# A change to a kernel

A Trainium2 kernel in raw Bass. Each change is traced through the code before it is run; then its result is given, and at the end why.

## The inputs

From the reference program:

~~~python
kernel_name = 'mk_xattn_ffn_d2_seqx_r4_f7cc3b'
~~~

The reference program's inputs, by name, type and shape:

~~~text
x: float32 [4, 512, 256]
ctx_1024: float32 [4, 512, 256]
mask_1x1xSxS_fk0: float32 [1, 1, 512, 512]
mask_Bx1x1xS_ff1: float32 [4, 1, 1, 512]
L0_xattn_wq1: float32 [256, 256]
L0_xattn_bq1: float32 [256]
L0_xattn_wk1: float32 [256, 256]
L0_xattn_bk1: float32 [256]
L0_xattn_wv1: float32 [256, 256]
L0_xattn_bv1: float32 [256]
L0_xattn_wo1: float32 [256, 256]
L0_xattn_bo1: float32 [256]
L0_xattn_wq2: float32 [256, 256]
L0_xattn_bq2: float32 [256]
L0_xattn_wk2: float32 [256, 256]
L0_xattn_bk2: float32 [256]
L0_xattn_wv2: float32 [256, 256]
L0_xattn_bv2: float32 [256]
L0_xattn_wo2: float32 [256, 256]
L0_xattn_bo2: float32 [256]
L0_xattn_w_ff1: float32 [256, 1024]
L0_xattn_b_ff1: float32 [1024]
L0_xattn_w_ff2: float32 [1024, 256]
L0_xattn_b_ff2: float32 [256]
L0_xattn_g1: float32 [256]
L0_xattn_be1: float32 [256]
L0_xattn_g2: float32 [256]
L0_xattn_be2: float32 [256]
L0_xattn_g3: float32 [256]
L0_xattn_be3: float32 [256]
L0_ffn_weight_q: int8 [256, 256]
L0_ffn_weight_scale: float32 [256]
L0_ffn_bias: float32 [256]
L1_xattn_wq_w: float32 [256, 256]
L1_xattn_wq_b: float32 [256]
L1_xattn_wk_w: float32 [256, 256]
L1_xattn_wk_b: float32 [256]
L1_xattn_wv_w: float32 [256, 256]
L1_xattn_wv_b: float32 [256]
L1_xattn_dense_w: float32 [256, 256]
L1_xattn_dense_b: float32 [256]
L1_ffn_router_w: float32 [16, 256]
L1_ffn_gate_up_w: float32 [16, 256, 512]
L1_ffn_down_w: float32 [16, 256, 256]
L1_ffn_shared_gate_w: float32 [512, 256]
L1_ffn_shared_up_w: float32 [512, 256]
L1_ffn_shared_down_w: float32 [256, 512]
~~~

## The kernel

This version passes the check below. Parts that the changes do not touch are left out, as marked.

~~~python
import itertools
from contextlib import ExitStack
import concourse.bass as bass
from concourse import mybir
ALU = mybir.AluOpType
ACT = mybir.ActivationFunctionType
AX = mybir.AxisListType
F32 = mybir.dt.float32
BF16 = mybir.dt.bfloat16
I8 = mybir.dt.int8
I32 = mybir.dt.int32
U32 = mybir.dt.uint32
B, S, D, H = 4, 512, 256, 16
DEPTH = D // H
P = 128
# ... lines 16 to 19 left out
NE, EH = 16, 256
# ... lines 21 to 32 left out
MAGIC = 1.5 * 2.0 ** 23
CAST = 1.0 / DEPTH ** 0.5
NEG = -1.0e9 / CAST
TT = B * QT
HT = SH // P
TOPK = 2
TILES = 2 * B * S // P + NE - 1
SLOTS = B * S
NOWHERE = 4.0 * SLOTS
# ... lines 42 to 69 left out
def batch_order():
# ... lines 71 to 105 left out
    for n, first in enumerate(START):
# ... lines 107 to 195 left out
        if a == 2:
# ... lines 197 to 208 left out
            if n == NB - 1:
                for m, step in enumerate((1.5, 2.5, 3.75, 5.5)):
                    place(e + step, ("gate", 0, m), ("up", 0, m))
                for m, step in enumerate((1.75, 2.75, 4, 6)):
                    place(e + step, ("swish", 0, m))
# ... lines 214 to 261 left out
def jobs_read(kind, *at):
    read_by_act = {"hT": "turn", "aT": "attT", "relu": "ff1", "swish": "gate"}
# ... lines 264 to 282 left out
SLOT = {name: i for i, name in enumerate(IN_BANK_S)}
JOB = {name: j for j, name in enumerate(job for op in ORDER for job in jobs_done(*op))}
READ = {}
for _engine in ("act", "dve"):
    for _op in ORDER:
        if jobs_read(*_op)[0] == _engine:
            for _job in jobs_read(*_op)[1]:
                READ[_job] = (_engine, 1 + sum(e == _engine for e, _ in READ.values()))
BANK, PAST = {}, {}
_free, _last = list(range(NM)), {}
for _op in ORDER:
    for _job in jobs_made(*_op):
        assert _free, _op
        BANK[_job] = _free.pop(0)
        PAST[_job] = _last.get(BANK[_job])
        _last[BANK[_job]] = _job
    for _job in jobs_read(*_op)[1]:
        _free.append(BANK[_job])
PART = {op[1:]: j for j, op in enumerate(op for op in ORDER if op[0] == "cut")}
def build(nc, x, ctxT, am, amT, pmrow, pmcol, wqkv, wo, bqk, brow, bff1, wff1, wff2, wi8,
          routerT, gate_up, down, sgT, suT, sdT, out):
    t_scr = nc.dram_tensor("t_scr", [B, S, D], F32, kind="Internal").ap()
    tag_scr = nc.dram_tensor("tag_scr", [NE * SLOTS, 2], F32, kind="Internal").ap()
    stack_scr = nc.dram_tensor("stack_scr", [NB, 2, H, DEPTH, NPAIR, S], BF16, kind="Internal").ap()
    lasting = ExitStack()
    def held(name, shape, dt):
        return lasting.enter_context(nc.sbuf_tensor(name, shape, dt))
    cnt = held("cnt", [P, NE], F32)
    identf = held("identf", [P, P], F32)
    acc = held("acc", [P, TT, D], F32)
    tags = held("tags", [P, TT, 2, 2], F32)
# ... lines 314 to 320 stand in the diff
    with ExitStack() as phase:
        def sb(name, shape, dt):
            return phase.enter_context(nc.sbuf_tensor(name, shape, dt))
        def sbs(name, shape, dt, count=B):
            return [sb(f"{name}{p}", shape, dt) for p in range(count)]
        def sem(name):
            return phase.enter_context(nc.semaphore(name))
        def sems(name, count=B):
            return [sem(f"{name}{p}") for p in range(count)]
        identb = sb("identb", [P, P], BF16)
        blank = sb("blank", [P, 2 * KD * DEPTH], F32)
        w_qkv = sb("w_qkv", [P, ATT, 3, KD, D], F32)
        w_o = sb("w_o", [P, ATT, KD, D], F32)
        w_i8 = sb("w_i8", [P, KD * D // 4], I32)
        w_i8b = sb("w_i8b", [P, KD, D], BF16)
        w_router = sb("w_router", [P, KD, NE], F32)
        b_qk = sb("b_qk", [P, ATT, 2, KD], F32)
        b_ff1 = sb("b_ff1", [P, FT], F32)
        NROW = 15
        b_row = sb("b_row", [P, NROW, D], F32)
        BV, BO, BFF2, GAIN, BETA, I8S, I8B = 0, 3, 6, 7, 10, 13, 14
        minus_half = sb("minus_half", [P, QT], F32)
        minus_magic = sb("minus_magic", [P, 1], F32)
        warm = sb("warm", [P, 1], F32)
        iota_e = sb("iota_e", [P, NE], F32)
        ones_b = sb("ones_b", [P, P], BF16)
        before = sb("before", [P, P], BF16)
        R = [acc[:, p * QT:(p + 1) * QT, :] for p in range(B)]
        T = sbs("T", [P, QT, D], F32)
        hT = sbs("hT", [P, KD, S], F32, EARLY_SHARED) + hT_last
# ... lines 351 to 380 left out
        lg = sb("lg", [P, QT, NE], F32)
        top = sb("top", [P, QT, 8], F32)
        topi = sb("topi", [P, QT, 8], U32)
        gate_e = sbs("gate_e", [P, QT, 2], F32)
        sel = sbs("sel", [P, 2, QT, NE], F32, 2)
        both = sbs("both", [P, QT, NE], BF16, 2)
        ranks = sb("ranks", [P, QT, NE], F32)
        route = sbs("route1", [P, QT, 4], F32)
        slotf = sb("slotf", [P, QT, 2], F32)
        bank = [phase.enter_context(nc.psum_tensor(f"bank{i}", [P, 512], F32)) for i in range(8)]
# ... lines 391 to 393 left out
        consts_pool = sem("consts_pool")
# ... lines 395 to 453 left out
        with nc.Block() as block:
            @block.sync
            def _(sp):
# ... lines 457 to 538 left out
                def turned(p):
                    sp.wait_ge(hn_ready[p], NORMS)
                    sp.dma_start(t_scr[p].rearrange("(t p) n -> p t n", p=P), T[p][:, :, :]).then_inc(row_out, 16)
                def shared_weights():
                    read_done(sp, ("ff2", B - 1, 1))
                    for i, w in enumerate((sgT, suT)):
                        sp.dma_start(s_gu[:, i, :, :], w.rearrange("(k p) n -> p k n", p=P)).then_inc(shared_in, 16)
                    sp.dma_start(s_dn, sdT.rearrange("(k p) n -> p k n", p=P)).then_inc(shared_in, 16)
                for kind, *at in ORDER:
# ... lines 548 to 555 left out
                    elif kind == "ones":
                        sp.wait_ge(consts_pool, 8)
# ... lines 558 to 567 left out
                    elif kind == "blank":
                        sp.wait_ge(consts_pool, 10)
                        sp.dma_start(tag_scr.rearrange("(p q) c -> p (q c)", p=P)
                                     .rearrange("p (q c) -> p q c", c=2 * KD * DEPTH),
                                     blank[:, :].unsqueeze(1)
                                     .broadcast_to([P, NE * SLOTS // P // (KD * DEPTH), 2 * KD * DEPTH]))\
                            .then_inc(blanked, 16)
                    elif kind == "shared":
                        shared_weights()
                    elif kind == "ctx":
                        context(*at)
                    elif kind == "cut":
                        parts_out(*at)
                    elif kind == "load":
                        load(*at)
                    elif kind == "tiles" and at[1] == 1:
                        maxima(at[0])
                    elif kind == "logits":
                        turned(*at)
                sp.wait_ge(row_out, 16 * B)
            @block.gpsimd
            def _(pool):
                pool.memset(identf[:, :], 0.0).then_inc(consts_pool, 1)
                pool.memset(identb[:, :], 0.0).then_inc(consts_pool, 1)
                pool.wait_ge(consts_pool, 2)
                for m in (identf, identb):
                    pool.affine_select(out=m[:, :], in_=m[:, :], compare_op=ALU.not_equal, fill=1.0, base=0,
                                       pattern=[[-1, P]], channel_multiplier=1).then_inc(consts_pool, 1)
                pool.iota(iota_e[:, :], [[1, NE]], base=0, channel_multiplier=0,
                          allow_small_or_imprecise_dtypes=True).then_inc(consts_pool, 1)
                pool.memset(minus_half[:, :], -0.5).then_inc(consts_pool, 1)
                pool.memset(minus_magic[:, :], -MAGIC).then_inc(consts_pool, 1)
                pool.memset(ones_b[:, :], 1.0).then_inc(consts_pool, 1)
                pool.wait_ge(consts_pool, 8)
                pool.affine_select(out=before[:, :], in_=ones_b[:, :], compare_op=ALU.is_gt, fill=0.0, base=0,
                                   pattern=[[1, P]], channel_multiplier=-1).then_inc(consts_pool, 1)
# ... lines 604 to 609 stand in the diff
                    ins.then_inc(pchain, 1)
                    pool.wait_ge(pchain, links[0])
                def root(p, i):
                    pool.wait_ge(ve_ready[p], i + 1)
                    pool.tensor_scalar(shift[p][:, :], mv[p][:, :, 0], -1.0, 0.0, ALU.mult, ALU.add)
                    link(pool.tensor_scalar(rstd[p][:, :], mv[p][:, :, 1], 1e-6 if i in (1, 2, 3) else 1e-5, 0.0,
                                            ALU.add, ALU.add))
                    link(pool.tensor_tensor(rstd[p][:, :], rstd[p][:, :], minus_half[:, :], ALU.pow))
                    pool.tensor_tensor(shift[p][:, :], shift[p][:, :], rstd[p][:, :], ALU.mult)\
                        .then_inc(rstd_ready[p], 1)
                def cut(n, what, m):
                    j = PART[(n, what, m)]
                    if j == 1:
                        return
                    s, r = parts[:, j % 2, :, :], rest[:, j % 2, :]
                    read_done(pool, ("col", n, what, m))
                    link(pool.tensor_scalar(s[:, 1, :], r, 1.0, 0.0, ALU.mult, ALU.add))
                    pool.tensor_tensor(s[:, 2, :], r, s[:, 1, :], ALU.subtract).then_inc(part_ready, 1)
                def minus(i):
                    pool.wait_ge(neg_ready, i + 1)
                    if i >= 2:
                        pool.wait_ge(rows_in[i % 2], 48 * (i // 2))
                    r = neg[:, i % 2, :]
                    link(pool.tensor_scalar(MR[:, i % 2, 0, :], r, 1.0, 0.0, ALU.mult, ALU.add))
                    link(pool.tensor_tensor(r, r, MR[:, i % 2, 0, :], ALU.subtract))
                    link(pool.tensor_scalar(MR[:, i % 2, 1, :], r, 1.0, 0.0, ALU.mult, ALU.add))
                    pool.tensor_tensor(MR[:, i % 2, 2, :], r, MR[:, i % 2, 1, :], ALU.subtract)\
                        .then_inc(mr_ready, 1)
                def norm(p, t):
                    pool.wait_ge(hn_ready[p], 4)
                    if (p, t) == (0, 0):
                        pool.wait_ge(late_in, LATE)
                    link(pool.tensor_tensor(T[p][:, t, :], T[p][:, t, :], b_row[:, GAIN + 2, :], ALU.mult))
                    pool.tensor_tensor(T[p][:, t, :], T[p][:, t, :], b_row[:, BETA + 2, :], ALU.add)\
                        .then_inc(norm_ready, 1)
                def quantise(p):
                    pool.wait_ge(xrec_ready, p + 1)
                    for t in range(QT):
                        ins = pool.tensor_scalar(T[p][:, t, :], T[p][:, t, :], xrec[:, t:t + 1], MAGIC,
                                                 ALU.mult, ALU.add)
                    ins.then_inc(grid_ready, 1)
                def step_of(p):
                    pool.wait_ge(amax_ready, p + 1)
                    pool.tensor_scalar(xscale[p][:, :], amax[:, :], 1e-6, 1.0 / 127.0, ALU.max, ALU.mult)\
                        .then_inc(xscale_ready, 1)
                def masks(p, i, t):
                    if t == 0:
# ... lines 657 to 659 left out
                        link(pool.tensor_scalar(col, col, -1.0, 0.0, ALU.mult, ALU.add))
                    m = mb[p % 2][:, QT * i + t, :]
                    if i == 0:
                        link(pool.tensor_tensor(m, m, pm_row[:, :], ALU.mult))
                        ins = pool.tensor_scalar(m, m, 1.0, NEG, ALU.add, ALU.mult)
                        if t == QT - 1:
                            ins.then_inc(mask_ready[0], 1)
                    else:
                        link(pool.tensor_scalar(m, m, pm_col[p][:, t:t + 1], 1.0, ALU.mult, ALU.add))
                        pool.tensor_scalar(m, m, NEG, 0.0, ALU.mult, ALU.add).then_inc(mask_ready[1], 1)
                def affine(p, i, half):
# ... lines 671 to 674 left out
                    for op, row_of in ((ALU.mult, GAIN), (ALU.add, BETA)):
                        ins = pool.tensor_tensor(rows, rows, b_row[:, row_of + i - 1, :].unsqueeze(1)
                                                 .broadcast_to([P, 2, D]), op)
                        if op is ALU.mult:
# ... lines 679 to 694 left out
                def dispatch(p, t):
                    pool.wait_ge(route_ready[p], 1)
                    pool.wait_ge(blanked, 16)
                    for k in range(2):
                        pool.indirect_dma_start(tag_scr, bass.IndirectOffsetOnAxis(slot[:, p * QT + t, k:k + 1], 0),
# ... lines 700 to 722 left out
            def _(act):
# ... lines 724 to 769 left out
                act.wait_ge(consts_pool, 8)
                act.activation(warm[:, :], ones_b[:, 0:1], ACT.Exp)
                act.wait_ge(early_in, EARLY)
                for kind, *at in ORDER:
# ... lines 774 to 798 left out
                    elif kind == "swish":
# ... lines 800 to 803 left out
                        read(("gate", p, m), (swish[:, i % 2, :],), ACT.Silu)
# ... lines 805 to 810 left out
            def _(pe):
# ... lines 812 to 815 left out
                def turn(kind, src, *at):
                    kd = at[-1]
                    m = bank_free((kind, *at))
                    for t in range(QT):
                        ins = pe.transpose(m[:, t * P:(t + 1) * P], src[:, t, kd * P:(kd + 1) * P], identf[:, :])
# ... lines 821 to 828 left out
                def tokens(name, half, src, w, nk, which=(0, 1), ks=None):
                    b = bank_free(name)
                    for i in which:
# ... lines 832 to 835 left out
                    if which[-1] == 1 and k == nk - 1:
# ... lines 837 to 844 left out
                def score_bank(*name):
                    slot = SLOT[name]
                    if slot >= NS:
                        kind, i = IN_BANK_S[slot - NS]
# ... lines 849 to 854 left out
                    return bankS[slot % NS][:, :]
# ... lines 856 to 866 left out
                def score_t(u, j):
# ... lines 868 to 883 left out
                    if on_pe:
                        if g == 0:
                            pe.wait_ge(mask_ready[1], QT * n + kt + 1)
                        pe.matmul(bankT[e % NT][:, :], identf[:, :], mb[n % 2][:, QT + kt, :],
# ... lines 888 to 909 left out
                def maxima_turned(i):
                    m = score_bank("max", i)
                    pe.wait_ge(s_read, (i + 1) * HG * QT)
                    pe.transpose(m[0:HG * QT, 0:P], Mx[:, i % 2, :, :].rearrange("p h t -> p (h t)"),
                                 identf[:, :]).then_inc(max_full, 1)
                def output_turned(i):
                    m = score_bank("oT", i)
                    pe.wait_ge(o_read, i + 1)
                    for t in range(QT):
                        ins = pe.transpose(m[:, t * P:(t + 1) * P],
                                           oT[:, i % 2, t * P:(t + 1) * P], identf[:, :])
                    ins.then_inc(out_full, 1)
                pe.wait_ge(consts_pool, 9)
                for i in range(WARM):
                    pe.matmul(bankT[0][:, 0:P], identf[:, :], identf[:, :], start=True, stop=True)
                pe.wait_ge(early_in, EARLY)
                for kind, *at in ORDER:
# ... lines 927 to 967 left out
                    elif kind in ("gate", "up"):
# ... lines 969 to 971 left out
                        columns((kind, *at), s_gu[:, ("gate", "up").index(kind), :, :], hT[p], at[1])
                    elif kind == "down":
                        read_done(pe, ("up", p, HT - 1))
                        tokens(("down", *at[0:2]), at[1], hid[p], s_dn, HT, (at[2],))
# ... lines 976 to 987 left out
                    elif kind == "logits":
                        read_done(pe, ("turn", p, NORMS - 1, KD - 1))
                        m = bank_free(("logits", p))
                        for t in range(QT):
                            for kd in range(KD):
                                ins = pe.matmul(m[:, t * NE:(t + 1) * NE], hT[p][:, kd, t * P:(t + 1) * P],
                                                w_router[:, kd, :], start=(kd == 0), stop=(kd == KD - 1))
                        ins.then_inc(m_full, 1)
                    elif kind == "rank":
                        m = bank_free(("rank", p))
                        pe.wait_ge(both_ready[p], 1)
                        for t in range(QT + 1):
                            for e in range(min(t + 1, QT)):
                                ins = pe.matmul(m[:, t * NE:(t + 1) * NE], (before if e == t else ones_b)[:, :],
# ... lines 1002 to 1004 left out
            def _(dve):
                links = [0]
                def link(ins):
                    links[0] += 1
                    ins.then_inc(chain, 1)
                    dve.wait_ge(chain, links[0])
# ... lines 1011 to 1033 left out
                def largest(p):
                    dve.wait_ge(hn_ready[p], 5)
                    dve.tensor_reduce(amax[:, :], T[p][:, :, :], AX.X, ALU.max, apply_absolute_value=True)\
# ... lines 1037 to 1042 left out
                def clamp(p):
                    dve.wait_ge(grid_ready, p + 1)
                    dve.tensor_scalar(T[p][:, :, :], T[p][:, :, :], MAGIC + 127.0, MAGIC - 128.0, ALU.min, ALU.max)\
                        .then_inc(clamped, 1)
                def first_mask():
                    dve.wait_ge(pm_in[0], 32)
                    link(dve.tensor_scalar(pm_row[:, :], pm_row[:, :], -1.0, None, ALU.mult))
                    dve.wait_ge(mask_in[0][0], 16)
                    for qt in range(QT):
                        m = mb[0][:, qt, :]
                        link(dve.tensor_tensor(m, m, pm_row[:, :], ALU.mult))
                        ins = dve.tensor_scalar(m, m, 1.0, NEG, ALU.add, ALU.mult)
                    ins.then_inc(mask_ready[0], 1)
                def cut(n, what, m):
# ... lines 1057 to 1060 left out
                    left(dve.scalar_tensor_tensor(out=rest[:, j % 2, :], in0=bank_of(("col", n, what, m))[:, :],
                                                  scalar=b_qk[:, n // B, "qk".index(what), m:m + 1],
                                                  in1=parts[:, j % 2, 0, :], op0=ALU.add, op1=ALU.subtract),
                         ("col", n, what, m))
                    if j == 1:
# ... lines 1066 to 1069 left out
                        dve.tensor_tensor(s[:, 2, :], r, s[:, 1, :], ALU.subtract).then_inc(part_ready, 1)
# ... lines 1071 to 1082 left out
                def maximum(v, qt):
# ... lines 1084 to 1096 left out
                    else:
                        dve.tensor_reduce(dst, b, AX.X, ALU.max).then_inc(s_read, 1)
# ... lines 1099 to 1101 left out
                    if g == 0 and j == 0:
                        dve.wait_ge(mask_ready[1], QT * n + u % QT + 1)
                    if u >= NP_ and j == 0:
                        dve.wait_ge(av_done, u - NP_ + 1)
                    dve.wait_ge(t_full, e + 1)
                    dve.tensor_tensor(prob[:, u % NP_, j, :], bankT[e % NT][:, :], mb[n % 2][:, QT + u % QT, :],
                                      ALU.add).then_inc(t_masked, 1)
                def tiles(u, j):
                    if 0 <= u < ALL and ON_DVE[u * HG + j]:
                        masked(u, j)
                    if u + LEAD < ALL:
                        maximum(u + LEAD, j)
                def merge(i):
                    n, g = GROUPS[i]
                    dve.wait_ge(out_full, i + 1)
                    m = bankS[SLOT["oT", i] % NS][:, :].rearrange("p (t h c) -> p t h c", t=QT, h=HG)
                    link(dve.reciprocal(rsum[:, i % 2, :, :], m[:, :, :, DEPTH]))
                    o = T[n % B][:, :, g * HG * DEPTH:(g + 1) * HG * DEPTH]
                    ins = dve.tensor_tensor(o.rearrange("p t (h c) -> p t h c", h=HG), m[:, :, :, 0:DEPTH],
                                            rsum[:, i % 2, :, :].unsqueeze(3).broadcast_to([P, QT, HG, DEPTH]),
                                            ALU.mult)
                    ins.then_inc(merged, 1)
                def add(kind, at, src, dst, half):
                    m = bank_of((kind, at, half))
                    left(dve.tensor_tensor(dst[:, 2 * half:2 * half + 2, :],
                                           m[:, :].rearrange("p (t n) -> p t n", t=2),
                                           src[:, 2 * half:2 * half + 2, :], ALU.add), (kind, at, half))
                    read_done(dve, (kind, at, half))
                def blanks():
                    dve.memset(cnt[:, :], 0.0)
# ... lines 1132 to 1137 stand in the diff
                    read_done(dve, ("gate", p, m))
                    left(dve.tensor_tensor(hid[p][:, m, :], bank_of(("up", p, m))[:, :], e, ALU.mult), ("up", p, m))
                for kind, *at in ORDER:
                    p = at[0] % B
                    if kind == "tiles":
                        tiles(*at)
                    elif kind == "stats":
                        statistics(*at)
                        if at == [0, 0, 1]:
                            blanks()
                            dve.wait_ge(early_in, EARLY)
                    elif kind == "fill" and at == [0, 0, 0]:
                        first_mask()
                    elif kind == "xrec":
                        shares(*at)
                    elif kind == "clamp":
                        clamp(*at)
                    elif kind == "apply":
                        if at == [0, 4, 0]:
                            dve.wait_ge(rows_first, 48)
                            dve.tensor_copy(w_i8b[:, :, :].rearrange("p k n -> p (k n)"), w_i8[:, :].bitcast(I8))
                    elif kind == "amax":
                        largest(*at)
                    elif kind == "merge":
                        merge(*at)
                    elif kind == "cut":
                        cut(*at)
                    elif kind == "val":
                        take_values(*at)
                    elif kind == "add":
# ... lines 1168 to 1182 left out
                    elif kind == "i8add":
                        half = at[1]
                        m = bank_of(("i8", p, half))
                        for i in range(2):
                            t = 2 * half + i
                            ins = dve.scalar_tensor_tensor(out=T[p][:, t, :], in0=m[:, i * D:(i + 1) * D],
                                                           scalar=xscale[p][:, t:t + 1], in1=b_row[:, I8S, :],
                                                           op0=ALU.mult, op1=ALU.mult)
# ... lines 1191 to 1195 left out
                    elif kind == "top":
                        m = bank_of(("logits", p))
                        left(dve.tensor_copy(lg[:, :, :].rearrange("p t e -> p (t e)"), m[:, 0:QT * NE]),
# ... lines 1199 to 1202 left out
                        else:
                            dve.wait_ge(consts_pool, 9)
                        for t in range(QT):
                            ins = dve.max(top[:, t, :], lg[:, t, :])
                        ins.then_inc(top_ready[p], 1)
                        dve.wait_ge(top_ready[p], 1)
                        for t in range(QT):
                            ins = dve.max_index(topi[:, t, :], top[:, t, :], lg[:, t, :])
                        link(ins)
                        link(dve.tensor_copy(route[p][:, :, 0:2], topi[:, :, 0:2]))
                        for t in range(QT):
                            for k in range(2):
                                ins = dve.tensor_scalar(sel[p % 2][:, k, t, :], iota_e[:, :], route[p][:, t, k:k + 1],
                                                        None, ALU.is_equal)
                        link(ins)
                        dve.tensor_tensor(both[p % 2][:, :, :], sel[p % 2][:, 0, :, :], sel[p % 2][:, 1, :, :],
                                          ALU.add).then_inc(both_ready[p], 1)
                    elif kind == "route":
                        dve.wait_ge(gate_sem[p], 1)
                        link(dve.tensor_scalar(gate_e[p][:, :, :], gate_e[p][:, :, :], 1.0, None, ALU.add))
                        dve.reciprocal(tags[:, p * QT:(p + 1) * QT, :, 1], gate_e[p][:, :, :])
                        m = bank_of(("rank", p))[:, 0:(QT + 1) * NE].rearrange("p (t e) -> p t e", e=NE)
                        link(dve.tensor_tensor(ranks[:, :, :], m[:, 0:QT, :],
                                               cnt[:, :].unsqueeze(1).broadcast_to([P, QT, NE]), ALU.add))
                        ins = dve.tensor_tensor(cnt[:, :], m[:, QT, :], cnt[:, :], ALU.add)
                        left(ins, ("rank", p))
                        read_done(dve, ("rank", p))
                        link(dve.tensor_tensor(sel[p % 2][:, :, :, :], sel[p % 2][:, :, :, :],
                                               ranks[:, :, :].unsqueeze(1).broadcast_to([P, 2, QT, NE]), ALU.mult))
                        link(dve.tensor_reduce(route[p][:, :, 2:4].rearrange("p t k -> p k t"), sel[p % 2][:, :, :, :],
                                               AX.X, ALU.add))
                        link(dve.scalar_tensor_tensor(out=slotf[:, :, :], in0=route[p][:, :, 0:2], scalar=float(SLOTS),
                                                      in1=route[p][:, :, 2:4], op0=ALU.mult, op1=ALU.add))
# ... lines 1236 to 1244 stand in the diff
            return phase.enter_context(nc.sbuf_tensor(name, shape, dt))
        def sem(name):
            return phase.enter_context(nc.semaphore(name))
        NX = 33
# ... lines 1249 to 1273 stand in the diff
        landed = sb("landed", [1, TILES + 2], F32)
        landings = sb("landings", [1, TILES], I32)
        home = sb("home", [P, TILES], U32)
        token = sb("token", [P, TILES], U32)
        xr = sb("xr", [P, NX, D], F32)
        spare = [h.rearrange("p k (a n) -> p (k a) n", n=D) for h in hT_last[0:2]]
        spare.append(s_gu.rearrange("p i k (a n) -> p (i k a) n", n=D))
        homes = [xr[:, i, :] for i in range(NX)] + [h[:, i, :] for h in spare for i in range(h.shape[1])]
        homes_free = NX * [0] + 4 * [HT] + 4 * [2 * HT] + 8 * [3 * HT]
        xT = sb("xT", [P, 3, KD, P], F32)
        sgt = sb("sgt", [P, 2, EH], F32)
        ht = sb("ht", [P, 2, EH // P, P], F32)
        yt = sb("yt", [P, NY, D], F32)
# ... lines 1287 to 1293 stand in the diff
        up_full = sem("up_full")
        sg_done = sem("sg_done")
        hid_done = sem("hid_done")
        y_full = sem("y_full")
        y_read = sem("y_read")
        chain2 = sem("chain2")
        xr_in = [sem(f"xr_in{i}") for i in range(ROWS_SEM)]
        xT_full = sem("xT_full")
        xT_read = sem("xT_read")
        gu_full = sem("gu_full")
        staged = sem("staged")
        sg_ready = sem("sg_ready")
        h_ready = sem("h_ready")
        yt_full = sem("yt_full")
        yt_read = sem("yt_read")
        sum_out = [sem(f"sum_out{i}") for i in range(NY)]
        rows_out = sem("rows_out")
        landings_ready = sem("landings_ready")
        apart = sem("apart")
        tokens_of = t_scr.rearrange("b s n -> (b s) n")
        table_of = tag_scr.rearrange("(r q) c -> r (q c)", q=P)
        sums = out.rearrange("b s n -> (b s) n")
        def rows_landed(s):
            if s < NY:
                return sum_out[s], 16
            return xr_in[(s - NY) % ROWS_SEM], 16 * ((s - NY) // ROWS_SEM + 1)
        with nc.Block() as block:
            @block.sync
            def _(sp):
                sp.wait_ge(table_in, 16)
                for n in range(NE):
                    sp.dma_start(w_gu[:, n, :, :], gate_up[n].rearrange("(k p) n -> p k n", p=P)).then_inc(w_in, 16)
                    sp.dma_start(w_dn[:, n, :, :], down[n].rearrange("(k p) n -> p k n", p=P)).then_inc(w_in, 16)
                o = out.rearrange("b (t p) n -> b p t n", p=P)
                for b in range(B):
                    if b >= EARLY_SHARED:
                        sp.wait_ge(y_read, (b - EARLY_SHARED + 1) * QT)
                    sp.dma_start(o[b], acc[:, b * QT:(b + 1) * QT, :]).then_inc(rows_out, 16)
                sp.wait_ge(landings_ready, 1)
                for s in range(1, TILES):
                    sp.wait_ge(sum_out[(s - 1) % NY],
                               sp.value_load(landings[0:1, s:s + 1], min_val=16, max_val=8 * TILES))
                    sp.sem_inc(apart, 1)
                for i in range(NY):
# ... lines 1338 to 1356 stand in the diff
                    if count > 16:
                        pool.wait_ge(landed_on, count - 16)
                    if homes_free[s]:
                        pool.wait_ge(up_full, homes_free[s])
                    pool.indirect_dma_start(homes[s], None, tokens_of,
                                            bass.IndirectOffsetOnAxis(token[:, s:s + 1], 0)).then_inc(landed_on, 16)
                for s in range(TILES):
                    if s >= ROWS_SEM and s % 2 == 0:
                        c, i = divmod((s - ROWS_SEM) // 2, QT + HT)
                        if i < QT:
                            pool.wait_ge(y_read, c * QT + i + 1)
                        else:
                            pool.wait_ge(sg_done, min((c + 1) * HT + i - QT + 2, LATE * HT))
                    rows(s)
                pool.wait_ge(rows_out, 16 * B)
                for s in range(TILES):
                    if s:
                        pool.wait_ge(apart, s)
                    pool.wait_ge(yt_read, s + 1)
                    pool.indirect_dma_start(sums, bass.IndirectOffsetOnAxis(home[:, s:s + 1], 0),
                                            yt[:, s % NY, :], None, bounds_check=SLOTS - 1, oob_is_err=False,
                                            compute_op=ALU.add).then_inc(sum_out[s % NY], 16)
            @block.scalar
            def _(act):
                for n in range(LATE * HT):
                    act.wait_ge(up_full, n + 1)
                    if n >= 2:
                        act.wait_ge(hid_done, n - 1)
                    act.activation(sg[:, n % 2, :], bank[(n % 2) * 2][:, :], ACT.Silu).then_inc(sg_done, 1)
                def stage(s):
                    e = act.value_load(tile_expert[0:1, s:s + 1], min_val=0, max_val=NE - 1)
# ... lines 1388 to 1390 left out
                act.wait_ge(w_in, 32 * NE)
# ... lines 1392 to 1394 left out
                for s in range(TILES + 1):
                    if s < TILES:
# ... lines 1397 to 1400 left out
                    if s + 2 < TILES:
                        stage(s + 2)
                    if s >= 1:
                        n = s - 1
                        act.wait_ge(yt_full, n + 1)
                        if n >= NY:
                            act.wait_ge(sum_out[n % NY], 16 + 16 * (n // NY))
                        act.activation(yt[:, n % NY, :], bank[4 + n % 4][:, 0:D], ACT.Identity,
                                       scale=gate[:, n:n + 1]).then_inc(yt_read, 1)
            @block.tensor
            def _(pe):
                def down_products(c):
                    pe.wait_ge(hid_done, HT * (c + 1))
                    for t in range(QT):
# ... lines 1415 to 1419 left out
                        for k in range(HT):
                            ins = pe.matmul(bank[4 + n % 4][:, 0:D], hid[:, c % 2, k, t * P:(t + 1) * P],
                                            s_dn[:, k, :], start=(k == 0), stop=(k == HT - 1))
                        ins.then_inc(y_full, 1)
                def turn_table():
                    pe.wait_ge(table_in, 16)
                    for i in range(2):
                        ins = pe.transpose(bank[7][:, i * TILES:(i + 1) * TILES], table[:, :, i],
                                           identf[0:TILES, 0:TILES])
                    ins.then_inc(table_turned, 1)
                for c in range(LATE):
                    for m in range(HT):
# ... lines 1432 to 1434 left out
                        for i in range(2):
                            for k in range(KD):
                                ins = pe.matmul(bank[(n % 2) * 2 + i][:, :], s_gu[:, i, k, m * P:(m + 1) * P],
                                                hT_last[c][:, k, :], start=(k == 0), stop=(k == KD - 1))
# ... lines 1439 to 1441 left out
                        if (c, m) == TURNED_AT:
                            turn_table()
                def turn_rows(s):
# ... lines 1445 to 1447 left out
                    for k in range(KD):
                        ins = pe.transpose(bank[s % 2][:, k * P:(k + 1) * P], homes[s][:, k * P:(k + 1) * P],
                                           identf[:, :])
# ... lines 1451 to 1461 left out
                    ins.then_inc(gu_full, 1)
                def down_product(s, e):
                    pe.wait_ge(h_ready, s + 1)
                    if s >= 4:
                        pe.wait_ge(yt_read, s - 3)
                    for k in range(EH // P):
                        ins = pe.matmul(bank[4 + s % 4][:, 0:D], ht[:, s % 2, k, :],
                                        w_dn[:, bass.ds(e, 1), k, :].rearrange("p a n -> p (a n)"),
                                        start=(k == 0), stop=(k == EH // P - 1))
                    ins.then_inc(yt_full, 1)
                pe.wait_ge(hid_done, LATE * HT - 1)
                turn_rows(0)
                turn_rows(1)
                down_products(LATE - 1)
                pe.wait_ge(w_in, 32 * NE)
                expert = []
                for s in range(TILES + 1):
                    if s < TILES:
                        expert.append(pe.value_load(tile_expert[0:1, s:s + 1], min_val=0, max_val=NE - 1))
                        gate_up_product(s)
                    if s + 2 < TILES:
                        turn_rows(s + 2)
                    if s == 1:
                        pe.wait_ge(y_read, LATE * QT)
                    if s >= 1:
                        down_product(s - 1, expert[s - 1])
            @block.vector
            def _(dve):
                links = [0]
                def link(ins):
# ... lines 1492 to 1518 stand in the diff
                    dve.tensor_copy(landings[:, 1:TILES], first_of[:, 1:TILES]).then_inc(landings_ready, 1)
                def addresses():
                    dve.wait_ge(table_turned, 1)
                    dve.tensor_copy(gate[:, :], bank[7][:, TILES:2 * TILES])
                    link(dve.tensor_copy(tag[:, :], bank[7][:, 0:TILES]))
                    dve.tensor_copy(home[:, :], tag[:, :])
                    dve.tensor_scalar(token[:, :], tag[:, :], SLOTS - 1.0, None, ALU.min).then_inc(token_ready, 1)
                def add_shared(c):
                    for t in range(QT):
                        n = c * QT + t
                        r = EARLY_SHARED * QT + n
# ... lines 1530 to 1548 stand in the diff
                        dve.wait_ge(gu_full, s - 2)
                    dve.tensor_copy(xT[:, s % 3, :, :].rearrange("p k n -> p (k n)"),
                                    bank[s % 2][:, 0:D]).then_inc(xT_read, 1)
                read_rows(0)
                read_rows(1)
                add_shared(LATE - 1)
                for s in range(TILES):
                    dve.wait_ge(sg_ready, s + 1)
                    if s >= 2:
                        dve.wait_ge(yt_full, s - 1)
                    dve.tensor_tensor(ht[:, s % 2, :, :].rearrange("p k n -> p (k n)"), bank[2 + s % 2][:, EH:2 * EH],
                                      sgt[:, s % 2, :], ALU.mult).then_inc(h_ready, 1)
                    if s + 2 < TILES:
                        read_rows(s + 2)
def kernel(**inputs):
    import numpy as np
    import concourse.bacc as bacc
    from concourse.bass_utils import run_bass_kernel_spmd as run
    t = {k: np.asarray(v) for k, v in inputs.items()}
    L0, L1 = "L0_xattn_", "L1_xattn_"
    def chunks(w):
        return w.reshape(-1, P, w.shape[1]).transpose(1, 0, 2)
    qkv = [[t[L0 + f"w{c}{n}"] for c in "qkv"] for n in (1, 2)] + [[t[L1 + f"w{c}_w"].T for c in "qkv"]]
    wqkv = np.concatenate([chunks(w) for ws in qkv for w in ws], axis=1)
    wo = np.concatenate([chunks(w) for w in (t[L0 + "wo1"], t[L0 + "wo2"], t[L1 + "dense_w"].T)], axis=1)
    bqk = np.concatenate([t[n].reshape(KD, P).T for n in (
        L0 + "bq1", L0 + "bk1", L0 + "bq2", L0 + "bk2", L1 + "wq_b", L1 + "wk_b")], axis=1)
    brow = np.stack([t[n] for n in (
        L0 + "bv1", L0 + "bv2", L1 + "wv_b", L0 + "bo1", L0 + "bo2", L1 + "dense_b", L0 + "b_ff2",
        L0 + "g1", L0 + "g2", L0 + "g3", L0 + "be1", L0 + "be2", L0 + "be3",
# ... lines 1579 to 1596 left out
~~~

## The check

Each version is built for the chip and then run in the instruction-level simulator with its race detector on. The run must end, and the outputs must be finite and agree with the reference within bounds. A version can fail by a data race, a semaphore race, a deadlock, NaN or inf, wrong values, a read of memory that it has not written, or a refusal by the build. The simulator fills memory that was never written with NaN and refuses most reads of bytes that still belong to an earlier tile. The race detector takes semaphore waits and drains, with what follows from them, as order. Queue order serves between TensorE's matmuls and transposes, except in the row-tile case below; on another engine it does not order a compute instruction's write after an earlier compute instruction's read, whatever the distance. It also counts as data races, when nothing orders them, two engines on one PSUM bank and 32-partition quadrant, reads included; two matmuls from different row tiles of one tiling mode into one bank and quadrant; and two Pool instructions in which different Q7 cores both read or both write the same 16 partitions, the cores being counted from each operand's start partition. A wait on an engine's compute instruction covers its earlier compute instructions. Most reads of SBUF or PSUM bytes last written under another tensor's name are refused, padding included.

## Change 1, to the kernel above

~~~diff
--- before.py
+++ after.py
@@ -314,7 +314,18 @@
     slot = held("slot", [P, TT, 2], U32)
     mask0 = held("mask0", [P, 2 * QT, S], F32)
     hT_last = [held(f"hT{p}", [P, KD, S], F32) for p in range(EARLY_SHARED, B)]
+    ones_e = held("ones_e", [P, NE], F32)
+    ntile = held("ntile", [P, NE], F32)
+    end = held("end", [P, NE], F32)
+    gone = held("gone", [P, NE], F32)
+    gone_tiles = held("gone_tiles", [P, NE], F32)
+    which = held("which", [P, 1], F32)
+    before_it = held("before_it", [P, 1], F32)
+    iota_p = held("iota_p", [P, 1], F32)
+    table_row = held("table_row", [P, 1], U32)
+    table = held("table", [TILES, P, 2], F32)
     tagged = lasting.enter_context(nc.semaphore("tagged"))
+    row_ready = lasting.enter_context(nc.semaphore("row_ready"))
     s_gu = mask0[:, 0:QT, :].rearrange("p (i k) n -> p i k n", i=2)
     s_dn = mask0[:, QT:QT + 2, :].rearrange("p a (b n) -> p (a b) n", n=D)
     swish = mask0[:, QT + 2:QT + 4, :]
@@ -604,6 +615,9 @@
                 pool.memset(blank[:, :], NOWHERE).then_inc(consts_pool, 1)
                 pool.iota(tags[:, :, :, 0], [[P, TT], [0, 2]], base=0, channel_multiplier=1,
                           allow_small_or_imprecise_dtypes=True).then_inc(consts_pool, 1)
+                pool.iota(iota_p[:, :], [[0, 1]], base=0, channel_multiplier=1,
+                          allow_small_or_imprecise_dtypes=True).then_inc(consts_pool, 1)
+                pool.memset(table[:, :, :], NOWHERE).then_inc(consts_pool, 1)
                 links = [0]
                 def link(ins):
                     links[0] += 1
@@ -1132,6 +1146,20 @@
                     for v in V:
                         dve.memset(v[:, :, :, :], 1.0)
                     dve.memset(bankO[:, :], 0.0).then_inc(consts_dve, 1)
+                def places():
+                    link(dve.memset(ones_e[:, :], 1.0))
+                    link(dve.tensor_scalar(ntile[:, :], cnt[:, :], 1.0 / P, (P - 1.0) / (2 * P), ALU.mult, ALU.add))
+                    link(dve.tensor_scalar(ntile[:, :], ntile[:, :], MAGIC, None, ALU.add))
+                    link(dve.tensor_scalar(ntile[:, :], ntile[:, :], -MAGIC, None, ALU.add))
+                    link(dve.tensor_tensor_scan(end[:, :], ones_e[:, :], ntile[:, :], 0.0, ALU.mult, ALU.add))
+                    dve.wait_ge(consts_pool, 13)
+                    link(dve.tensor_scalar(gone[:, :], end[:, :], iota_p[:, 0:1], None, ALU.is_le))
+                    dve.tensor_reduce(which[:, :], gone[:, :], AX.X, ALU.add)
+                    link(dve.tensor_tensor(gone_tiles[:, :], gone[:, :], ntile[:, :], ALU.mult))
+                    link(dve.tensor_reduce(before_it[:, :], gone_tiles[:, :], AX.X, ALU.add))
+                    link(dve.scalar_tensor_tensor(out=which[:, :], in0=which[:, :], scalar=float(SLOTS // P),
+                                                  in1=iota_p[:, :], op0=ALU.mult, op1=ALU.add))
+                    dve.tensor_tensor(table_row[:, :], which[:, :], before_it[:, :], ALU.subtract).then_inc(row_ready, 1)
                 def hidden(p, m):
                     i = p * HT + m
                     e = swish[:, i % 2, :]
@@ -1236,9 +1264,11 @@
                         if p == 0:
                             dve.wait_ge(consts_pool, 11)
                         dve.tensor_copy(slot[:, p * QT:(p + 1) * QT, :], slotf[:, :, :]).then_inc(route_ready[p], 1)
-    experts(nc, cnt, identf, acc, tags, slot, hT_last, s_gu, s_dn, swish, tagged, t_scr, tag_scr,
+                        if p == B - 1:
+                            places()
+    experts(nc, end, table_row, table, identf, acc, hT_last, s_gu, s_dn, swish, tagged, row_ready, t_scr, tag_scr,
             gate_up, down, out)
-def experts(nc, cnt, identf, acc, tags, slot, hT_last, s_gu, s_dn, sg, tagged, t_scr, tag_scr,
+def experts(nc, end, table_row, table, identf, acc, hT_last, s_gu, s_dn, sg, tagged, row_ready, t_scr, tag_scr,
             gate_up, down, out):
     with ExitStack() as phase:
         def sb(name, shape, dt):
@@ -1249,25 +1279,15 @@
         ROWS_SEM = 8
         NY = 4
         LATE = B - EARLY_SHARED
-        TURNED_AT = (0, 2)
+        TURNED_AT = (0, 0)
         w_gu = sb("w_gu", [P, NE, KD, 2 * EH], F32)
         w_dn = sb("w_dn", [P, NE, EH // P, D], F32)
         tile_expert = sb("tile_expert", [1, TILES], I32)
         hid = sb("hid2", [P, 2, HT, S], F32)
         w_now = hid[:, 1, :, :].rearrange("p (i k) n -> p i k n", i=2)
         iota_t = sb("iota_t", [1, TILES], F32)
-        iota_p = sb("iota_p", [P, 1], F32)
-        ones_e = sb("ones_e", [P, NE], F32)
-        ntile = sb("ntile", [P, NE], F32)
-        end = sb("end", [P, NE], F32)
         past = sb("past", [1, TILES, NE], F32)
         texp = sb("texp", [1, TILES], F32)
-        gone = sb("gone", [P, NE], F32)
-        gone_tiles = sb("gone_tiles", [P, NE], F32)
-        which = sb("which", [P, 1], F32)
-        before_it = sb("before_it", [P, 1], F32)
-        table_row = sb("table_row", [P, 1], U32)
-        table = sb("table", [TILES, P, 2], F32)
         tag = sb("tag", [P, TILES], F32)
         gate = sb("gate", [P, TILES], F32)
         first_of = sb("first_of", [1, TILES], F32)
@@ -1287,7 +1307,6 @@
         bank = [phase.enter_context(nc.psum_tensor(f"ebank{i}", [P, 512], F32)) for i in range(8)]
         w_in = sem("w_in")
         consts = sem("consts")
-        row_ready = sem("row_ready")
         table_in = sem("table_in")
         table_turned = sem("table_turned")
         token_ready = sem("token_ready")
@@ -1338,19 +1357,15 @@
                     sp.wait_ge(sum_out[i], 16 + 16 * ((TILES + NY - 1 - i) // NY))
             @block.gpsimd
             def _(pool):
-                pool.iota(iota_t[:, :], [[1, TILES]], base=0, channel_multiplier=0,
-                          allow_small_or_imprecise_dtypes=True).then_inc(consts, 1)
-                pool.iota(iota_p[:, :], [[0, 1]], base=0, channel_multiplier=1,
-                          allow_small_or_imprecise_dtypes=True).then_inc(consts, 1)
-                pool.memset(table[:, :, :], NOWHERE).then_inc(consts, 1)
-                pool.iota(landed[0:1, 1:TILES + 2], [[16, (TILES + 1) // NY], [0, NY]], base=16, channel_multiplier=0,
-                          allow_small_or_imprecise_dtypes=True).then_inc(consts, 1)
-                pool.wait_ge(consts, 4)
                 pool.wait_ge(row_ready, 1)
                 pool.wait_ge(tagged, 32 * TT)
                 pool.indirect_dma_start(table[:, :, :].rearrange("s p c -> s (p c)"), None, table_of,
                                         bass.IndirectOffsetOnAxis(table_row[0:TILES, 0:1], 0),
                                         bounds_check=NE * SLOTS // P - 1, oob_is_err=False).then_inc(table_in, 16)
+                pool.iota(iota_t[:, :], [[1, TILES]], base=0, channel_multiplier=0,
+                          allow_small_or_imprecise_dtypes=True).then_inc(consts, 1)
+                pool.iota(landed[0:1, 1:TILES + 2], [[16, (TILES + 1) // NY], [0, NY]], base=16, channel_multiplier=0,
+                          allow_small_or_imprecise_dtypes=True).then_inc(consts, 1)
                 pool.wait_ge(token_ready, 1)
                 def rows(s):
                     landed_on, count = rows_landed(s)
@@ -1492,27 +1507,13 @@
                     links[0] += 1
                     ins.then_inc(chain2, 1)
                     dve.wait_ge(chain2, links[0])
-                def places():
-                    link(dve.memset(ones_e[:, :], 1.0))
-                    link(dve.tensor_scalar(ntile[:, :], cnt[:, :], 1.0 / P, (P - 1.0) / (2 * P), ALU.mult, ALU.add))
-                    link(dve.tensor_scalar(ntile[:, :], ntile[:, :], MAGIC, None, ALU.add))
-                    link(dve.tensor_scalar(ntile[:, :], ntile[:, :], -MAGIC, None, ALU.add))
-                    link(dve.tensor_tensor_scan(end[:, :], ones_e[:, :], ntile[:, :], 0.0, ALU.mult, ALU.add))
+                def tile_experts():
                     dve.wait_ge(consts, 2)
-                    link(dve.tensor_scalar(gone[:, :], end[:, :], iota_p[:, 0:1], None, ALU.is_le))
-                    dve.tensor_reduce(which[:, :], gone[:, :], AX.X, ALU.add)
-                    link(dve.tensor_tensor(gone_tiles[:, :], gone[:, :], ntile[:, :], ALU.mult))
-                    link(dve.tensor_reduce(before_it[:, :], gone_tiles[:, :], AX.X, ALU.add))
-                    link(dve.scalar_tensor_tensor(out=which[:, :], in0=which[:, :], scalar=float(SLOTS // P),
-                                                  in1=iota_p[:, :], op0=ALU.mult, op1=ALU.add))
-                    dve.tensor_tensor(table_row[:, :], which[:, :], before_it[:, :], ALU.subtract).then_inc(row_ready, 1)
-                def tile_experts():
                     link(dve.tensor_tensor(past[:, :, :], iota_t[0:1, :].unsqueeze(2).broadcast_to([1, TILES, NE]),
                                            end[0:1, :].unsqueeze(1).broadcast_to([1, TILES, NE]), ALU.is_ge))
                     link(dve.tensor_reduce(texp[:, :], past[:, :, :], AX.X, ALU.add))
                     link(dve.tensor_scalar(texp[:, :], texp[:, :], NE - 1.0, None, ALU.min))
                     link(dve.tensor_copy(tile_expert[:, :], texp[:, :]))
-                    dve.wait_ge(consts, 4)
                     link(dve.tensor_tensor(first_of[:, 1:TILES], texp[:, 1:TILES], texp[:, 0:TILES - 1], ALU.not_equal))
                     link(dve.scalar_tensor_tensor(out=first_of[:, 1:TILES], in0=first_of[:, 1:TILES], scalar=16.0,
                                                   in1=landed[:, 1:TILES], op0=ALU.mult, op1=ALU.add))
@@ -1530,19 +1531,17 @@
                         dve.wait_ge(y_full, n + 1)
                         dve.tensor_tensor(acc[:, r, :], bank[4 + n % 4][:, 0:D], acc[:, r, :], ALU.add)\
                             .then_inc(y_read, 1)
-                places()
                 for c in range(LATE):
                     for m in range(HT):
                         n = c * HT + m
                         dve.wait_ge(sg_done, n + 1)
                         dve.tensor_tensor(hid[:, c % 2, m, :], bank[(n % 2) * 2 + 1][:, :], sg[:, n % 2, :],
                                           ALU.mult).then_inc(hid_done, 1)
-                        if n == 0:
+                        if (c, m) == TURNED_AT:
+                            addresses()
                             tile_experts()
                         if c and m == 0:
                             add_shared(c - 1)
-                        if (c, m) == TURNED_AT:
-                            addresses()
                 def read_rows(s):
                     dve.wait_ge(xT_full, s + 1)
                     if s >= 3:
~~~

### Trace

1. Hunks, in order.
 - `held` block: ones_e, ntile, end, gone, gone_tiles, which, before_it, iota_p, table_row, table and semaphore `row_ready` become lasting.
 - Pool constants: two more increments of `consts_pool` (iota_p, table memset).
 - First block's vector code: `places()` is added on semaphore `chain`.
 - "route": `places()` runs at `p == B - 1`.
 - `experts` signature: cnt, tags and slot leave; end, table_row, table and row_ready enter.
 - Phase-2 tensors and `row_ready` are dropped; TURNED_AT goes from (0,2) to (0,0).
 - Phase-2 Pool: the gather comes first, and `consts` counts to 2.
 - Phase-2 vector: `places()` is removed; `addresses()` then `tile_experts()` run at TURNED_AT.

2. `consts_pool` counts. identf and identb give 2, the two affine_selects 4, iota_e 5, minus_half 6, minus_magic 7, ones_b 8, `before` 9, blank 10, tags 11. The new iota_p gives 12 and table 13. Existing waits are at 2, 8, 9, 10 and 11, all met by the same Pool prefix as before, since the additions come last. `dve.wait_ge(consts_pool, 13)` needs both new writes, and nothing printed adds a fourteenth. The number is right.

3. New Pool operands. TILES = 2·4·512/128 + 15 = 47, so `table` is [47, 128, 2] fp32, 1024 B on 47 partitions. iota_p is [128, 1]. Both are SBUF writes starting at partition 0, into bytes no neighbouring Pool instruction uses. Pool has to avoid PSUM here, and it does.

4. Does `places()` read a finished `cnt`? The route branch writes `ins = dve.tensor_tensor(cnt[:, :], m[:, QT, :], cnt[:, :], ALU.add)`, then `left(ins, ("rank", p))` and `read_done(dve, ("rank", p))`. Vector pipelines do not make a same-engine read-after-write safe, by the Trainium skill's VectorE page, so that wait matters; it precedes several linked instructions and then `places()`. Route p = 3 must be the last of the four; the generator of ORDER is left out. The `p == 0` wait for 11 already treats batch 0 as first, and no printed line reverses the sequence.

5. Chain inside `places()`. ones_e, three ntile steps and the scan are each linked. After the wait for 13, gone is linked. `tensor_reduce(which, ...)` is not linked itself, but the following gone_tiles is, and a wait on an engine's compute instruction covers its earlier compute instructions. All operands start at partition 0, so no instruction has two SBUF inputs in different quadrants. Values are unchanged: counts 0..2048 are rounded through MAGIC as before.

6. Names and closures. `link` in the first block increments `chain` with its own counter. The `which` parameter of PE's `tokens` is local to that function. The call passes nc, end, table_row, table, identf, acc, hT_last, s_gu, s_dn, swish, tagged, row_ready, t_scr, tag_scr, gate_up, down, out, and the definition lists the same order with `sg` for swish. Does `experts` still use cnt, tags or slot? The only printed uses of cnt were in the removed `places()`; tags and slot have none. Some act and PE lines are unprinted.

7. Removed Pool waits: `pool.wait_ge(consts, 4)` ordered the table memset before the gather. Is the gather still behind the memset? `row_ready` is incremented by table_row, which follows `dve.wait_ge(consts_pool, 13)`; Pool waits `row_ready` 1 before the gather, so order follows transitively. `tagged` at 32·TT still covers the scatters. Rows past the bound keep NOWHERE, under the same tensor name. A lasting `row_ready` can be set in block one and read in block two, like `tagged`.

8. `consts` now reaches 2: iota_t 1, landed 2. `tile_experts` waits for 2 before the first use of iota_t, and that also covers `landed`, read later. Dropping the wait for 4 removes nothing needed. iota_p's reader moved with it to block one.

9. Cycle check at TURNED_AT (0,0). PE issues n = 0 into banks 0 and 1, then `turn_table` waits table_in. Pool's gather needs only row_ready and tagged, both from block one. Act does Silu n = 0, dve writes hid n = 0, hid_done 1, then waits table_turned. PE's stall ends with the gather, so table_turned arrives. `tile_experts` waits on two Pool iotas queued behind the gather's issue, with no wait between. No ring is formed. SP waits table_in as before.

10. Bank 7. Transposes fill columns 0..93 of bank 7, and `addresses()` reads both halves. The next writer is `down_products(0)` at n = 3, which starts after `hid_done >= HT` (4). hid n = 1..3 are behind `addresses()` in the vector stream, so a wait on them covers those reads. Gate, up and hid use banks 0..3, so no bank is shared in that window.

11. Consumers of tile_expert, gate, home and token. PE waits `hid_done >= LATE*HT - 1` before its value_loads; homes_free ends at 3·HT, so LATE = 3 and HT = 4 and this is 11. Act's loop ends with hid_done >= 10. Both cover hid instructions after `tile_experts()`, whose `tile_expert` copy is linked. Pool waits token_ready, which also covers home. SP waits landings_ready. A middle tile, s = 20, uses these same columns. s = 46 stays inside 47 columns.

12. Space. Phase one grows by 5·64 + 4·4 + 1024 = 1360 B per partition before padding; phase two is level. The phase-one total cannot be formed, since lines are left out.

13. Weighing. The riskiest new access is the gather writing `table` over a memset made in the previous block. One line that closes it is `dve.wait_ge(consts_pool, 13)` ahead of `.then_inc(row_ready, 1)`. Remaining doubt lies in phase-one space and unprinted lines. The forecast is a pass.

Verdict before the run: it passes the check (chance of passing: 87 in 100).

### Result

The version passed the check. It also gave the right result on a Trainium2 chip.

## Why change 1 passed

A near version failed with a data race:

~~~text
RaceCondition: Single-core race (core 0)
READ(iota_t) without proper synchronization with prior op WRITE(iota_t) which is Pool instruction #637, but this READ is only synchronized with Pool instructions through #635.
Prior Instruction I-14863 :  PL Iota out=[dt.float32@iota_t_set:[[47, 1], [1, 47]]] pattern=[[1, 47]] base=0 channel_multiplier=0  update:S[consts]++1
Current Instruction I-18385 : DVE TensorTensor out=[dt.float32@past_set:[[752, 1], [1, 752]]] in=[dt.float32@iota_t_set:[[47, 1], [1, 47], [0, 16]], dt.float32@end_set:[[16, 1], [0, 47], [1, 16]]] op=AluOpType.is_ge  update:S[chain2]++1
~~~

From that version to this one:

~~~diff
--- before.py
+++ after.py
@@ -1509,4 +1509,5 @@
                     dve.wait_ge(chain2, links[0])
                 def tile_experts():
+                    dve.wait_ge(consts, 2)
                     link(dve.tensor_tensor(past[:, :, :], iota_t[0:1, :].unsqueeze(2).broadcast_to([1, TILES, NE]),
                                            end[0:1, :].unsqueeze(1).broadcast_to([1, TILES, NE]), ALU.is_ge))
@@ -1514,5 +1515,4 @@
                     link(dve.tensor_scalar(texp[:, :], texp[:, :], NE - 1.0, None, ALU.min))
                     link(dve.tensor_copy(tile_expert[:, :], texp[:, :]))
-                    dve.wait_ge(consts, 2)
                     link(dve.tensor_tensor(first_of[:, 1:TILES], texp[:, 1:TILES], texp[:, 0:TILES - 1], ALU.not_equal))
                     link(dve.scalar_tensor_tensor(out=first_of[:, 1:TILES], in0=first_of[:, 1:TILES], scalar=16.0,
~~~

The easiest place to break was `iota_t`. In the kernel before the change, `places()` ran first in the vector stream and held `dve.wait_ge(consts, 2)`, which also covered the `iota_t` iota, since that was the first `consts` increment. The change moves `places()` into the first block, where it waits on `consts_pool` 13 instead, and it puts the two Pool iotas after the gather.

`addresses()` waits for `table_turned`. That follows the gather's completion through `table_in` and PE, but says nothing of Pool instructions issued after the gather. What keeps the read right is `dve.wait_ge(consts, 2)` as the first line of `tile_experts()`: iota_t is increment 1, landed is 2.

The near version had that wait only before `first_of`, after `past` had already read `iota_t`. Its message names the pair: the Pool iota, instruction #637, and the vector TensorTensor `is_ge` writing `past`, synchronized only through #635. That the known part ends at the gather's chain is likely; the message does not name #635. The rule, that an engine's read of another engine's write must be ordered after that write by waits or drains, or by what follows from them, comes from the message, the check's description and the Trainium skill's account of independent engines.

The table memset is ordered before the gather by `consts_pool` 13 and then `row_ready`.

The trace in hindsight. The forecast was right. Step 8 decided it: it recounts `consts` as "iota_t 1, landed 2" and places the wait for 2 before the first use of iota_t, exactly what the near version lacked. Step 13 ranked the gather over the memset as riskiest instead; step 7 closes that one soundly.

Recounted: 13 `consts_pool` increments, 47 tiles, columns 0..93 of bank 7, 12 hid products with waits at 11 and 10, 1360 B of growth.

Step 4 rested on the unprinted generator of ORDER, step 6 partly on unprinted act and PE lines, and steps 10 and 11 on the unprinted call of `down_products(0)` and the value of EARLY_SHARED. The pass settles the space doubt of step 12.

To carry over. When a block holding a semaphore wait is moved out of an engine's stream, and its producers are placed behind a DMA, check that each remaining first read of their outputs is still ordered after them, by a wait on that increment or by other waits or drains, with what follows from them. A wait on the DMA's result does not cover what the issuing engine ran afterwards.
